# A change to a kernel

A Trainium2 kernel in raw Bass. Each change is traced through the code before it is run; then its result is given, and at the end why.

## The inputs

From the reference program:

~~~python
kernel_name = 'mk_conv_attn_hybrid_d2_conv_nchw512_r2_15d6fb'
~~~

The reference program's inputs, by name, type and shape:

~~~text
x: float32 [4, 256, 32, 32]
L0_conv_Wq: float32 [32, 256]
L0_conv_bq: float32 [32]
L0_conv_Wk: float32 [32, 256]
L0_conv_bk: float32 [32]
L0_conv_Wv: float32 [256, 256]
L0_conv_bv: float32 [256]
L0_conv_alpha: float32 [1]
L1_attn_proxy: float32 [16, 256]
L1_ffn_gate_w: float32 [8, 256]
L1_ffn_w1: float32 [8, 256, 1024]
L1_ffn_b1: float32 [8, 1024]
L1_ffn_w2: float32 [8, 1024, 256]
L1_ffn_b2: float32 [8, 256]
~~~

## The kernel

This version passes the check below. Parts that the changes do not touch are left out, as marked.

~~~python
from contextlib import ExitStack
import concourse.bass as bass
from concourse import mybir
from concourse.alu_op_type import AluOpType as ALU
F32 = mybir.dt.float32
F32R = mybir.dt.float32r
BF16 = mybir.dt.bfloat16
I32 = mybir.dt.int32
U32 = mybir.dt.uint32
ACT = mybir.ActivationFunctionType
AX = mybir.AxisListType
P = 128
B, C, N = 4, 256, 1024
KT = C // P
IT = N // P
NT = B * IT
TOK = B * N
MID = 32
HALF = 512
NP = 16
E, F = 8, 1024
# ... lines 22 to 28 left out
CAP = TOK
# ... lines 30 to 32 left out
COLS = (E * CAP + E * PAIR) // P
CELLS = E * CAP // P
# ... lines 35 to 39 left out
def done(i):
    return i + (CREDIT + 1)
def wait_apart(eng, sem, value):
    eng.wait_ge(sem, value)
# ... lines 44 to 53 left out
class Tokens:
    def __init__(self, keep, sem):
# ... lines 56 to 61 left out
        self.stat_d, self.mv_d, self.inv_d, self.inv_step, self.prods_d = (
            sem("tok_" + n) for n in ("stats", "mean_var", "inv_std", "inv_steps", "products"))
        self.top_d, self.rel_d, self.exp_d, self.total_d, self.weights_d = (
            sem("tok_" + n) for n in ("prod_max", "prod_rel", "prod_exp", "prod_sum", "weights"))
# ... lines 66 to 71 left out
    def products(self, pool, fixed, lo, hi, n):
# ... lines 73 to 81 left out
        pool.tensor_tensor(shift, self.mv[:, lo:hi, 0], fixed.minus_one[:, :].to_broadcast([P, m]), ALU.mult)
        pool.tensor_tensor(inv, self.mv[:, lo:hi, 1], fixed.eps[:, :].to_broadcast([P, m]), ALU.add).then_inc(self.inv_step, 1)
# ... lines 84 to 86 left out
        pool.tensor_tensor(shift, shift, inv, ALU.mult).then_inc(self.inv_step, 1)
        pool.tensor_tensor(prods, prods, wide(inv, NP), ALU.mult)
        pool.wait_ge(self.inv_step, n * 6 + 3)
        pool.tensor_tensor(spare, each(self.sums[:, 0:NP], NP), wide(shift, NP), ALU.mult).then_inc(self.inv_step, 1)
        pool.tensor_tensor(gated, each(self.sums[:, NP:EXT], E), wide(shift, E), ALU.mult)
        pool.wait_ge(self.inv_step, n * 6 + 4)
        pool.tensor_tensor(prods, prods, spare, ALU.add).then_inc(self.prods_d, 1)
        pool.wait_ge(self.prods_d, n + 1)
        pool.tensor_tensor(spare[:, :, 0:E], gates, wide(inv, E), ALU.mult).then_inc(self.inv_step, 1)
        pool.wait_ge(self.inv_step, n * 6 + 5)
        pool.tensor_tensor(gated, gated, spare[:, :, 0:E], ALU.add).then_inc(self.inv_step, 1)
# ... lines 98 to 100 left out
    def relative(self, pool, lo, hi, n):
        pool.wait_ge(self.inv_step, n * 6 + 6)
        pool.wait_ge(self.top_d, n + 1)
        pool.tensor_tensor(self.weights[:, lo:hi, :], self.t[:, lo:hi, C:C + NP],
                           self.top[:, lo:hi].unsqueeze(2).to_broadcast([P, hi - lo, NP]), ALU.subtract).then_inc(self.rel_d, 1)
    def exponential(self, act, lo, hi, n):
        act.wait_ge(self.rel_d, n + 1)
        act.activation(self.weights[:, lo:hi, :], self.weights[:, lo:hi, :], ACT.Exp, scale=float(NP) ** -0.5
                       ).then_inc(self.exp_d, 1)
    def sums_of_weights(self, dve, lo, hi, n):
        total = self.total[:, lo:hi]
        dve.wait_ge(self.exp_d, n + 1)
        dve.tensor_reduce(total, self.weights[:, lo:hi, :], AX.X, ALU.add).then_inc(self.total_d, 1)
        dve.wait_ge(self.total_d, n * 2 + 1)
        dve.reciprocal(total, total).then_inc(self.total_d, 1)
    def whole_weights(self, pool, lo, hi, n):
        weights = self.weights[:, lo:hi, :]
        pool.wait_ge(self.total_d, n * 2 + 2)
        pool.tensor_tensor(weights, weights, self.total[:, lo:hi].unsqueeze(2).to_broadcast([P, hi - lo, NP]),
                           ALU.mult).then_inc(self.weights_d, 1)
# ... lines 121 to 126 left out
def build(nc, x_ch, x_tok, wqk4, bqk4, wv_t, wv, bv, bv_t, alpha, proxy_t, gate_t, w1, b1_t, w2, b2, out):
    wsplit = nc.dram_tensor("wsplit", [E, P, WROW], F32, kind="Internal").ap()
    normed = nc.dram_tensor("normed", [TOK + PAD, XW], F32, kind="Internal").ap()
    with ExitStack() as outer:
        def sem(name):
            return outer.enter_context(nc.semaphore(name))
        def keep(name, shape, dt=F32):
            return outer.enter_context(nc.sbuf_tensor(name, shape, dt))
        tok = Tokens(keep, sem)
# ... lines 136 to 141 left out
        stage_a(nc, sem, tok, wbuf, ident, fixed, xraw, wsplit, normed, proxy_t, gate_t,
# ... lines 143 to 145 left out
        records = keep("records", [P, COLS], I32)
        stage_b(nc, sem, tok, wbuf, wsplit, ident, fixed, xn, tabs, bias1, bias2, records, normed, b1_t, b2, out)
        stage_c(nc, sem, wbuf, ident, tabs, bias1, bias2, records, wsplit, normed, out)
def stage_a(nc, sem, tok, wbuf, ident, fixed, xraw, wsplit, normed, proxy_t, gate_t,
            x_ch, x_tok, wqk4, bqk4, wv_t, wv, bv, bv_t, alpha, w1, w2):
    with ExitStack() as ctx:
        def sb(name, shape, dt=F32):
            return ctx.enter_context(nc.sbuf_tensor(name, shape, dt))
        xh, xl = sb("xh", [P, KT, N], F32R), sb("xl", [P, KT, N], F32R)
        wqh, wql = sb("wqh", [P, KT, P], F32R), sb("wql", [P, KT, P], F32R)
        bqk = sb("bqk", [P, 1])
# ... lines 157 to 159 left out
        qk3 = sb("qk3", [P, 2, N], F32R)
# ... lines 161 to 174 left out
        wv_nat = early(KT * P + KT * VW, [KT, C], "p (k m) -> p k m", k=KT)
        zero_row = early(KT * P + KT * VW + KT * C, [PAD // P, XW], "p (k m) -> p k m", k=PAD // P)
        ps_sc = ctx.enter_context(nc.psum_tensor("ps_sc", [P, N], F32))
        ps_pt = [ctx.enter_context(nc.psum_tensor(f"ps_pt{i}", [P, N], F32)) for i in range(2)]
        ps_o = ctx.enter_context(nc.psum_tensor("ps_o", [P, 2, HALF], F32))
        ps_wide, ps_sums = ps_o[:, 0, 0:KT * EXT], ps_o[:, 1, 0:2 * EXT]
        wqk_in, consts, x_in, tok_in = sem("a_wqk_in"), sem("a_consts"), sem("a_x_in"), sem("a_tok_in")
# ... lines 182 to 188 stand in the diff
        recip = sem("a_recip")
        summed, added = sem("a_summed"), sem("a_added")
        norm_set, zero_ok, padding_out = sem("a_norm_set"), sem("a_zero_row"), sem("a_padding_out")
        w_in, w_hi, w_lo = [sem("a_w1_in"), sem("a_w2_in")], sem("a_w_hi"), sem("a_w_lo")
        w_out = [[sem(f"a_w{part + 1}_out{par}") for part in range(2)] for par in range(2)]
        def images(eng, image):
            with eng.Fori(0, B - 2) as b:
# ... lines 196 to 200 left out
        def _(sp):
# ... lines 202 to 206 left out
            sp.dma_start(bqk[:, :], bqk4).then_inc(consts, 16)
# ... lines 208 to 213 left out
            def load(e, part):
                src = (w1, w2)[part][bass.ds(e, 1)].rearrange("a (k p) f -> p (a k) f", p=P)
                dst = wraw[:, part].rearrange("p (k f) -> p k f", k=(KT, FT)[part])
                sp.dma_start(dst, src).then_inc(w_in[part], 16)
# ... lines 218 to 244 left out
        def _(pool):
# ... lines 246 to 261 left out
            def image(b, more):
                mine = tok.t[:, bass.ds(b * IT, IT), C:CW]
                for ch in range(4):
                    js = slice(2 * ch, 2 * ch + 2)
                    pool.wait_ge(v_hi, done(b * 4 + ch))
                    pool.tensor_copy(mine[:, js, :], vf[:, ch % 2, :, CW:VW])
                    pool.tensor_tensor(vl[:, js, :], vf[:, ch % 2, :, 0:CW], vh[:, js, :].bitcast(F32),
                                       ALU.subtract).then_inc(v_ok, 1)
                static = isinstance(b, int)
                if not more:
                    tok.relative(pool, *BATCHES[0], 0)
                for par in range(2):
                    for part in range(2):
                        if more and (par, part) == (0, 1):
                            pool.wait_ge(x_hi, b + 3)
                            pool.tensor_tensor(xl[:, :, :], xraw[:, :, :], xh[:, :, :].bitcast(F32),
                                               ALU.subtract).then_inc(x_split, 1)
                        if not more and (par, part) == (1, 0):
# ... lines 280 to 283 left out
                        for i in range(PIECES):
                            last = pool.tensor_tensor(wbuf[:, par, at + n + i * m:at + n + (i + 1) * m],
                                                      wraw[:, part, i * m:(i + 1) * m],
                                                      wbuf[:, par, at + i * m:at + (i + 1) * m].bitcast(F32), ALU.subtract)
                        last.then_inc(w_lo, 1)
                        if static and more and (par, part) == (0, 1):
                            tok.products(pool, fixed, *BATCHES[0], 0)
                        if not more and (par, part) == (0, 0):
                            tok.products(pool, fixed, *BATCHES[1], 1)
                        if not more and (par, part) == (0, 1):
                            tok.products(pool, fixed, *BATCHES[2], 2)
                            tok.relative(pool, *BATCHES[1], 1)
                            tok.whole_weights(pool, *BATCHES[0], 0)
                if not more:
                    for n in (1, 2):
                        tok.whole_weights(pool, *BATCHES[n], n)
            images(pool, image)
# ... lines 301 to 307 stand in the diff
                              ).then_inc(x_in, 16)
            def high_qk(b):
                act.wait_ge(qk_mm, done(b))
                act.wait_ge(scored, done(b * IT - 1))
# ... lines 312 to 317 stand in the diff
                    if ch == 0:
                        act.wait_ge(summed, done(b * IT - 1))
                    act.activation(vh[:, 2 * ch:2 * ch + 2, :], vf[:, ch % 2, :, 0:CW], ACT.Copy).then_inc(v_hi, 1)
                def exp_tile(it):
                    act.wait_ge(maxed, done(b * IT + it))
                    act.wait_ge(turned, done(b * IT + it - 2))
                    col = slice(it % 4, it % 4 + 1)
                    act.activation(prob[:, it % 2], ps_sc[:, :], ACT.Exp, bias=negmax[:, col],
                                   accum_out=rowsum[:, col]).then_inc(exped, 1)
                def hi_tile(it):
                    act.wait_ge(turned, done(b * IT + it))
                    act.wait_ge(summed, done(b * IT + it - 2))
                    act.activation(pth[:, it % 2], ps_pt[it % 2].rearrange("p (j i) -> p j i", j=IT),
                                   ACT.Copy).then_inc(pt_hi, 1)
# ... lines 332 to 337 left out
                    act.activation(wbuf[:, par, at + half * n:at + (half + 1) * n], wraw[:, part, half * n:(half + 1) * n],
                                   ACT.Copy).then_inc(w_hi, 1)
                high_v(0)
                exp_tile(0)
                high_v(1)
                high_v(2)
                exp_tile(1)
# ... lines 345 to 355 stand in the diff
                    if not more and it == 1:
                        tok.exponential(act, *BATCHES[0], 0)
                    if not more and it == IT - 2:
                        for n in (1, 2):
                            tok.exponential(act, *BATCHES[n], n)
                    if it == 2 and more:
                        act.wait_ge(x_in, (b + 2) * 16)
                        act.wait_ge(v_mm, done(b * 4 + 3))
                        act.activation(xh[:, :, :], xraw[:, :, :], ACT.Copy).then_inc(x_hi, 1)
                    if it == 6 and more:
# ... lines 366 to 369 left out
            for k in range(KT):
                act.activation(xh[:, k], xraw[:, k], ACT.Copy).then_inc(x_hi, 1)
            act.wait_ge(x_split, 2)
            load_x(1)
            act.wait_ge(consts, 64)
            high_qk(0)
            images(act, image)
# ... lines 377 to 383 stand in the diff
            for k in range(KT):
                last = dve.tensor_copy(bv_wide[:, k, :], bv_col[:, k:k + 1].to_broadcast([P, P]))
            last.then_inc(bv_spread, 1)
            dve.wait_ge(wqk_in, 16)
            dve.tensor_copy(wqh[:, :, :], wq_raw).then_inc(wsm_hi, 1)
            dve.wait_ge(wsm_hi, 1)
            dve.tensor_tensor(wql[:, :, :], wq_raw, wqh[:, :, :].bitcast(F32), ALU.subtract).then_inc(wsm_ok, 1)
            for k in range(KT):
                dve.wait_ge(x_hi, k + 1)
                dve.tensor_tensor(xl[:, k], xraw[:, k], xh[:, k].bitcast(F32), ALU.subtract).then_inc(x_split, 1)
            dve.wait_ge(consts, 64)
            dve.wait_ge(ext_mm, 1)
            dve.tensor_scalar(wv_raw[:, :, C:CW], ps_wide.rearrange("p (k n) -> p k n", k=KT), alb[:, 0:1], None, ALU.mult)
            dve.tensor_scalar(wv_raw[:, :, 0:C], wv_raw[:, :, 0:C], alb[:, 0:1], None, ALU.mult).then_inc(ext_d, 1)
            dve.tensor_copy(tok.sums[:, :], ps_sums[:, 0:EXT])
            dve.tensor_scalar(bvb[:, 0, C:CW], ps_sums[:, EXT:2 * EXT], alb[:, 0:1], None, ALU.mult)
            dve.tensor_scalar(bvb[:, 0, 0:C], bvb[:, 0, 0:C], alb[:, 0:1], None, ALU.mult).then_inc(ext_d, 1)
            dve.wait_ge(ext_d, 2)
            dve.tensor_copy(wvh[:, :, :], wv_raw).then_inc(wsm_hi, 1)
            dve.wait_ge(wsm_hi, 2)
# ... lines 404 to 416 stand in the diff
                    dve.wait_ge(v_ok, done(b * 4 + ch - 2))
                    src = ps_pt[1][:, :].rearrange("p (j c) -> p j c", j=2) if ch % 2 == 0 else ps_o[:, :, :]
                    dve.tensor_tensor(vf[:, ch % 2], src[:, :, 0:VW], bvb[:, :, :].to_broadcast([P, 2, VW]),
                                      ALU.add).then_inc(v_full, 1)
                def max_tile(it):
                    dve.wait_ge(scored, done(b * IT + it))
                    dve.tensor_reduce(negmax[:, it % 4:it % 4 + 1], ps_sc[:, :], AX.X, ALU.max, negate=True).then_inc(maxed, 1)
                def low_tile(it):
                    h = it % 2
                    dve.wait_ge(pt_hi, done(b * IT + it))
                    dve.tensor_tensor(ptl[:, h], ps_pt[h].rearrange("p (j i) -> p j i", j=IT), pth[:, h].bitcast(F32),
                                      ALU.subtract).then_inc(pt_ok, 1)
                def statistics(g):
                    wait_apart(dve, added, done(g))
                    dve.bn_stats(tok.stat[:, bass.ds(g, 1), :].rearrange("p a c -> p (a c)"),
                                 tok.t[:, bass.ds(g, 1), 0:C].rearrange("p a c -> p (a c)")).then_inc(tok.stat_d, 1)
                def routing_weights(it):
                    if more and it < 2:
                        tok.mean_var(dve, it * IT, (it + 1) * IT, 0, it == 1)
                    if more and it == IT - 2:
                        tok.largest(dve, *BATCHES[0], 0)
                    if not more and it == 0:
                        tok.mean_var(dve, *BATCHES[1], 1)
                    if not more and it == EARLY:
                        tok.mean_var(dve, *BATCHES[2], 2)
                        tok.sums_of_weights(dve, *BATCHES[0], 0)
                    if not more and it in (3, 5):
                        n = it // 2
                        tok.largest(dve, *BATCHES[n], n)
                    if not more and it == IT - 1:
# ... lines 447 to 455 left out
                for it in range(IT):
# ... lines 457 to 459 left out
                        max_tile(it + 2)
                    if it:
                        statistics(g - 1)
                    dve.wait_ge(exped, done(g))
                    dve.reciprocal(scale[:, col], rowsum[:, col]).then_inc(recip, 1)
                    if it + 1 < IT:
                        low_tile(it + 1)
# ... lines 467 to 486 stand in the diff
            for s in (qk_mm, v_mm, scored, turned, summed):
                pe.sem_inc(s, CREDIT)
            def extend():
                pg = [wv_raw[:, k, CW:VW] for k in range(KT)]
                pe.wait_ge(ext_in, 64)
                for c in range(KT):
# ... lines 493 to 505 left out
            def project_qk(b):
                pe.wait_ge(x_split, b + 2)
                pe.wait_ge(exped, done(b * IT - 1))
                for n in range(N // HALF):
                    cols = slice(n * HALF, (n + 1) * HALF)
                    for k in range(KT):
                        last = mm3(pe, ps_sc[:, cols], (wqh[:, k], wql[:, k]), (xh[:, k, cols], xl[:, k, cols]),
                                   k == 0, k == KT - 1)
                last.then_inc(qk_mm, 1)
            def image(b, more):
                pe.wait_ge(pt_ok, done(b * IT - 1))
                def project_v(ch):
                    if ch == 1:
                        pe.wait_ge(added, done(b * IT - 1))
                    if ch >= 2:
                        pe.wait_ge(v_full, done(b * 4 + ch - 2))
                    for j in range(2):
                        dst = ps_pt[1][:, j * HALF:j * HALF + VW] if ch % 2 == 0 else ps_o[:, j, 0:VW]
                        rows = slice((2 * ch + j) * P, (2 * ch + j + 1) * P)
                        for k in range(KT):
                            last = mm3(pe, dst, (xh[:, k, rows], xl[:, k, rows]),
                                       (wvh[:, k], wvl[:, k]), k == 0, k == KT - 1)
                    last.then_inc(v_mm, 1)
# ... lines 529 to 534 stand in the diff
                        last = pe.matmul(ps_sc[:, cols], qk3[0:3 * MID, 0, it * P:(it + 1) * P], qk3[0:3 * MID, 1, cols],
                                         start=True, stop=True)
                    last.then_inc(scored, 1)
                def turn(it):
                    pe.wait_ge(exped, done(b * IT + it))
                    pe.wait_ge(pt_ok, done(b * IT + it - 2))
                    if it == 1:
                        pe.wait_ge(v_full, done(b * 4 + 2))
# ... lines 543 to 545 left out
                def weigh(it):
                    pe.wait_ge(pt_ok, done(b * IT + it))
                    pe.wait_ge(added, done(b * IT + it - 2))
# ... lines 549 to 561 left out
                for it in range(IT):
# ... lines 563 to 566 left out
                    if more and it == IT - 2:
# ... lines 568 to 572 left out
def stage_b(nc, sem, tok, wbuf, wsplit, ident, fixed, xn, tabs, bias1, bias2, records, normed, b1_t, b2, out):
    with ExitStack() as ctx:
        def sb(name, shape, dt=F32):
            return ctx.enter_context(nc.sbuf_tensor(name, shape, dt))
        def ps(name, shape):
            return ctx.enter_context(nc.psum_tensor(name, shape, F32))
        KB = 2 * B
        STRIDE = P + 2 * NP
        causal, before, ones = sb("causal", [P, P]), sb("before", [P, P], BF16), sb("ones", [P, P], BF16)
# ... lines 582 to 588 stand in the diff
        prod_t, weight_t = sb("prod_t", [P, 2, P]), sb("weight_t", [P, 2, B, P])
        attn = sb("attn", [P, B, P])
        state = sb("state", [P, 2, XW])
        stat2, mv2 = sb("stat2", [P, B, 6]), sb("mv2", [P, B, 2])
        inv2, shift2 = sb("inv2", [P, B]), sb("shift2", [P, B])
        x2 = sb("x2", [P, 2, B, XW])
        raw_logit, mean_gate, logit = sb("raw_logit", [P, B, E]), sb("mean_gate", [P, B, E]), sb("logit", [P, B, E])
# ... lines 596 to 599 left out
        counts_m = sb("counts_m", [P, E], BF16)
        newly = sb("newly", [P, 2, E])
        rank = sb("rank", [P, B, E])
        hot_rank = sb("hot_rank", [P, 2, B, E])
        place_f, place_i = sb("place_f", [P, KB]), sb("place_i", [P, KB], I32)
        spot_i, spot = sb("spot_i", [P, 2, KB], I32), sb("spot", [P, 2, KB])
        gap, gap_exp, gap_den = sb("gap", [P, B]), sb("gap_exp", [P, B]), sb("gap_den", [P, B])
# ... lines 607 to 613 stand in the diff
        passed, starts, first = sb("passed", [P, PAIRS]), sb("starts", [P, PAIRS]), sb("first", [P, PAIRS])
# ... lines 615 to 621 stand in the diff
            return [sem("b_" + n) for n in names.split()]
        const0, routing_set, zeroed, second_in, biases_in = sems("const0 routing_set zeroed second_in biases_in")
        prep_d, turn_in, turn_mm, turned_d, x1_d = sems("prepared turn_in turn_mm turned x_normed")
        a_mm, state_mm, out_mm, rank_mm, rec_mm = sems("a_mm state_mm out_mm rank_mm rec_mm")
        attn_d, state_d, tok_d, stat2_d, mv2_d, raw_d, mg_d = sems("attn state tok stats2 mean_var2 raw_logit mean_gate")
        logit_d, top_d, gap_d, topid_d, topf_d, hot_d, chose_d, rank_d = sems(
            "logit top gap top_id top_f hot chose rank")
# ... lines 629 to 632 left out
        lane_d, lane_tile_d, lane_part_d, tile_d, cell_d = sems("lane lane_tile lane_part tile_no cell")
# ... lines 634 to 672 left out
        def _(pool):
            for s in (prep_d, turn_in, var2_d, inv2_d, shift2_d, gap2_d, w2_d, hs_d, combined, newly_d, count_d, tile_d):
# ... lines 675 to 693 left out
            def relative_gap(c):
                pool.wait_ge(gap_d, done(c))
                pool.wait_ge(inv2_d, done(c))
                pool.tensor_tensor(gap[:, :], gap[:, :], inv2[:, :], ALU.mult).then_inc(gap2_d, 1)
            def count(c, par):
                pool.wait_ge(chose_d, done(c))
                pool.tensor_tensor(newly[:, :, :], chose[:, par, 0:2], chose[:, par, 2:4], ALU.add).then_inc(newly_d, 1)
                pool.wait_ge(newly_d, done(c * 2))
                pool.tensor_tensor(newly[:, 0, :], newly[:, 0, :], newly[:, 1, :], ALU.add).then_inc(newly_d, 1)
                pool.wait_ge(newly_d, done(c * 2 + 1))
                pool.wait_ge(rank_mm, done(c))
                pool.tensor_tensor(counts_m[:, :], counts_m[:, :], newly[:, 0, :], ALU.add).then_inc(count_d, 1)
            def combine(c, par):
                pool.wait_ge(w1_d, done(c))
                pool.tensor_tensor(share[:, 1, :], gap_exp[:, :], share[:, 0, :], ALU.mult).then_inc(w2_d, 1)
                pool.wait_ge(w2_d, done(c))
                pool.tensor_tensor(hot_share[:, :, :, :], hot[:, par], share[:, :, :].unsqueeze(3).to_broadcast([P, 2, B, E]),
                                   ALU.mult).then_inc(hs_d, 1)
                pool.wait_ge(hs_d, done(c))
                if exists(c - 2):
                    pool.wait_ge(x2_out[par], (c - par) * 8)
# ... lines 715 to 721 stand in the diff
                pool.wait_ge(x2_d, done(c - 1))
                pool.tensor_tensor(shift2[:, :], mv2[:, :, 0], fixed.minus_one[:, :].to_broadcast([P, B]), ALU.mult)
                pool.tensor_tensor(inv2[:, :], mv2[:, :, 1], fixed.eps[:, :].to_broadcast([P, B]), ALU.add).then_inc(var2_d, 1)
                pool.wait_ge(var2_d, done(c))
                pool.tensor_tensor(inv2[:, :], inv2[:, :], fixed.minus_half[:, :].to_broadcast([P, B]), ALU.pow).then_inc(inv2_d, 1)
                pool.wait_ge(inv2_d, done(c))
                pool.tensor_tensor(shift2[:, :], shift2[:, :], inv2[:, :], ALU.mult).then_inc(shift2_d, 1)
# ... lines 729 to 746 left out
            pool.memset(before[:, :], 1.0).then_inc(const0, 1)
            pool.memset(ones[:, :], 1.0)
            pool.wait_ge(const0, 3)
            pool.affine_select(out=causal[:, :], in_=causal[:, :], compare_op=ALU.is_ge, fill=0.0, base=0,
                               pattern=[[1, P]], channel_multiplier=-1).then_inc(routing_set, 1)
            pool.affine_select(out=before[:, :], in_=before[:, :], compare_op=ALU.is_gt, fill=0.0, base=0,
                               pattern=[[1, P]], channel_multiplier=-1)
# ... lines 754 to 760 stand in the diff
                      ).then_inc(routing_set, 1)
            pool.wait_ge(routing_set, 2)
            tok.products(pool, fixed, *BATCHES[LAST], LAST)
            body(-1, 1)
            tok.relative(pool, *BATCHES[LAST], LAST)
            tok.whole_weights(pool, *BATCHES[LAST], LAST)
            for i in range(0, 2):
# ... lines 768 to 770 left out
        def _(act):
            for s in (turned_d, x1_d, gexp_d, x2_d, lane_part_d, lane_tile_d):
                act.sem_inc(s, CREDIT)
            def apply(dst, tiles, inv_std, shift):
                for b in range(B):
                    last = act.activation(dst[:, b, 0:C], tiles[:, b, :], ACT.Identity, bias=shift[:, b:b + 1],
# ... lines 777 to 789 left out
            def evacuate_turned(c, par):
                act.wait_ge(turn_mm, done(c))
                act.wait_ge(out_mm, done(c - 2))
                act.activation(prod_t[:, par], ps_turn[:, 0:P], ACT.Copy)
                for b in range(B):
                    rows = slice(b * 2 * NP, b * 2 * NP + NP)
                    last = act.activation(weight_t[rows, par, b, :], ps_turn[rows, P:2 * P], ACT.Copy)
                last.then_inc(turned_d, 1)
            def number_lanes(c, par):
                act.wait_ge(lane_d, done(c))
                act.wait_ge(rec_mm, done(c - 2))
                act.activation(lane_part[:, par], lane[:, :, :], ACT.Copy, scale=part_id[:, 0:1]).then_inc(lane_part_d, 1)
                act.wait_ge(tile_d, done(c - 1))
                mine = lane[:, :, :].rearrange("p (k b) l -> p b k l", k=2)
                for b in range(B):
                    last = act.activation(lane_tile[:, par].rearrange("p (k b) l -> p b k l", k=2)[:, b], mine[:, b], ACT.Copy,
                                          scale=tile_no[:, b:b + 1])
                last.then_inc(lane_tile_d, 1)
# ... lines 808 to 829 left out
        def _(dve):
# ... lines 831 to 834 left out
            def mask(c):
                dve.wait_ge(a_mm, done(c))
                dve.tensor_tensor(attn[:, :, :], ps_a[:, :].rearrange("p (b t) -> p b t", b=B),
                                  causal[:, :].unsqueeze(1).to_broadcast([P, B, P]), ALU.mult).then_inc(attn_d, 1)
            def grow_state(c, par):
# ... lines 840 to 842 left out
                dve.tensor_tensor(state[:, 1 - par], ps_state[:, 0:XW], state[:, par], ALU.add).then_inc(state_d, 1)
            def add_out(c):
                dve.wait_ge(out_mm, done(c))
                dve.tensor_tensor(raw_logit[:, :, :], ps_out[:, :, C:XW], chunk_of(tok.t[:, :, :], c)[:, :, C + NP:CW],
                                  ALU.add).then_inc(raw_d, 1)
                dve.tensor_tensor(chunk_tiles(tok, c), ps_out[:, :, 0:C], chunk_tiles(tok, c), ALU.add).then_inc(tok_d, 1)
            def read_rank(c):
                dve.wait_ge(rank_mm, done(c))
                dve.tensor_tensor(rank[:, :, :], ps_rank.rearrange("p (b e) -> p b e", b=B),
                                  place0[:, :].unsqueeze(1).to_broadcast([P, B, E]), ALU.add).then_inc(rank_d, 1)
# ... lines 853 to 863 left out
            def logits(c):
                dve.wait_ge(mv2_d, done(c))
                dve.tensor_tensor(mean_gate[:, :, :], tok.sums[:, NP:EXT].unsqueeze(1).to_broadcast([P, B, E]),
                                  mv2[:, :, 0:1].to_broadcast([P, B, E]), ALU.mult).then_inc(mg_d, 1)
                dve.wait_ge(mg_d, done(c))
                dve.tensor_tensor(logit[:, :, :], raw_logit[:, :, :], mean_gate[:, :, :], ALU.subtract).then_inc(logit_d, 1)
            def first_share(c):
                dve.wait_ge(gexp_d, done(c))
                dve.wait_ge(combined, done(c - 1))
                dve.tensor_scalar(gap_den[:, :], gap_exp[:, :], 1.0, None, ALU.add).then_inc(den_d, 1)
                dve.wait_ge(den_d, done(c))
                dve.reciprocal(share[:, 0, :], gap_den[:, :]).then_inc(w1_d, 1)
            def choose(c):
# ... lines 877 to 882 left out
                dve.tensor_tensor(gap[:, :], top[:, :, 1], top[:, :, 0], ALU.subtract).then_inc(gap_d, 1)
# ... lines 884 to 886 left out
            def rank_chosen(c, par):
                dve.wait_ge(rank_d, done(c))
                dve.tensor_tensor(hot_rank[:, :, :, :], hot[:, par], rank[:, :, :].unsqueeze(1).to_broadcast([P, 2, B, E]),
                                  ALU.mult).then_inc(hotrank_d, 1)
            def find_places(c):
                dve.wait_ge(hotrank_d, done(c))
                dve.tensor_reduce(place_f[:, :], hot_rank[:, :, :, :].rearrange("p k b e -> p (k b) e"), AX.X, ALU.add
# ... lines 894 to 905 left out
            def mark_cells(c, par):
                dve.wait_ge(spot_d, done(c))
                dve.wait_ge(lane_tile_d, done(c - 1))
                dve.wait_ge(lane_part_d, done(c - 1))
                for kb in range(KB):
                    last = dve.tensor_scalar(lane[:, kb, :], lane_id[:, :], spot[:, 0, kb:kb + 1], None, ALU.is_equal)
                last.then_inc(lane_d, 1)
                dve.wait_ge(rec_mm, done(c - 2))
                for kb in range(KB):
                    last = dve.tensor_scalar(cell[:, par, kb, :], column_id[:, :], spot[:, 1, kb:kb + 1], None, ALU.is_equal)
                last.then_inc(cell_d, 1)
            def mark(c, par):
# ... lines 918 to 920 left out
                for k in range(2):
                    last = dve.tensor_tensor(hot[:, par, k], expert_id[:, :].unsqueeze(1).to_broadcast([P, B, E]),
                                             top_f[:, :, k:k + 1].to_broadcast([P, B, E]), ALU.is_equal)
                last.then_inc(hot_d, 1)
                dve.wait_ge(hot_d, done(c))
                dve.tensor_tensor(chose[:, par], hot[:, par, 0], hot[:, par, 1], ALU.add).then_inc(chose_d, 1)
# ... lines 927 to 957 left out
            def make_table():
                n = 0
                def then(instruction):
                    nonlocal n
                    n += 1
                    instruction.then_inc(table_step, 1)
                    dve.wait_ge(table_step, n)
# ... lines 965 to 967 left out
                then(dve.tensor_scalar(count_i[:, :], ps_count, float(PAIR - 1), None, ALU.add))
                then(dve.tensor_scalar(tiles_i[:, :], count_i[:, :], PAIR.bit_length() - 1, None, ALU.arith_shift_right))
                then(dve.tensor_scalar(n_tiles[:, :], tiles_i[:, :], 1.0, None, ALU.max))
                then(dve.tensor_tensor_scan(ends[:, :], ones[:, 0:E], n_tiles[:, :], 0.0, ALU.mult, ALU.add))
                dve.tensor_copy(tabs[:, T_TOTAL, 0:1], ends[:, E - 1:E])
                then(dve.tensor_tensor(past[:, :, :], tile_id[:, :].unsqueeze(2).to_broadcast([P, PAIRS, E]),
                                       per_pair(ends[:, :]), ALU.is_ge))
                then(dve.tensor_reduce(passed[:, :], past[:, :, :], AX.X, ALU.add))
                then(dve.tensor_tensor(picked[:, :, :], past[:, :, :], per_pair(n_tiles[:, :]), ALU.mult))
                then(dve.tensor_reduce(starts[:, :], picked[:, :, :], AX.X, ALU.add))
                then(dve.tensor_tensor(starts[:, :], tile_id[:, :], starts[:, :], ALU.subtract))
                then(dve.tensor_scalar(starts[:, :], starts[:, :], float(PAIR // P), None, ALU.mult))
                then(dve.scalar_tensor_tensor(out=tabs[:, T_COLUMN, :], in0=passed[:, :], scalar=float(CAP // P),
                                              in1=starts[:, :], op0=ALU.mult, op1=ALU.add))
                then(dve.tensor_scalar(expert[:, :], passed[:, :], float(E - 1), None, ALU.min))
                dve.tensor_copy(tabs[:, T_EXPERT, :], expert[:, :])
                dve.tensor_scalar(tabs[:, T_NEXT, :], expert[:, :], 1.0, float(E - 1), ALU.add, ALU.min)
# ... lines 985 to 989 left out
                then(dve.tensor_copy(expert_i[:, :], expert[:, :]))
                dve.tensor_scalar(tabs[:, T_BUFFER, :], expert_i[:, :], 1, None, ALU.bitwise_and)
                then(dve.scalar_tensor_tensor(out=tabs[:, T_FIRST, 1:PAIRS], in0=expert[:, 1:PAIRS], scalar=float(E - 1),
                                              in1=first[:, 1:PAIRS], op0=ALU.is_lt, op1=ALU.mult))
            def decode():
                def then(instruction, n):
# ... lines 996 to 1008 stand in the diff
            dve.memset(prod[:, 1], 0.0)
            dve.memset(weight_t[:, 1], 0.0).then_inc(zeroed, 1)
            tok.mean_var(dve, *BATCHES[LAST], LAST)
            dve.memset(counts_m[:, :], 0.0)
            dve.memset(nothing[:, :], 0.0).then_inc(zeroed, 1)
            dve.wait_ge(routing_set, 2)
# ... lines 1015 to 1023 left out
        def _(pe):
            for s in (turn_mm, a_mm, state_mm, out_mm, rank_mm, rec_mm):
                pe.sem_inc(s, CREDIT)
            def turn(c):
# ... lines 1028 to 1031 left out
                pe.transpose(ps_turn[:, 0:P], prod_in[:, :, :].rearrange("p b n -> p (b n)"), ident[:, :])
                pe.transpose(ps_turn[:, P:2 * P], weight_in[:, :, :].rearrange("p b n -> p (b n)"), ident[:, :]
# ... lines 1034 to 1054 left out
            def rank_choices(c, par):
# ... lines 1056 to 1058 left out
                    pe.wait_ge(turned_d, done(c + 2))
                mine = chose[:, par]
                pe.matmul(ps_rank, before[:, :], mine.rearrange("p b e -> p (b e)"), start=True, stop=False)
                for d in range(1, B):
                    pe.matmul(ps_rank[:, d * E:B * E], ones[:, :], mine[:, 0:B - d, :].rearrange("p b e -> p (b e)"),
                              start=False, stop=False)
                for b in range(B):
# ... lines 1066 to 1079 stand in the diff
                    output(i, par)
                if exists(i - 1):
                    rank_choices(i - 1, 1 - par)
                if isinstance(i, int) and i == CH + 1:
                    pe.wait_ge(count_d, done(CH - 1))
                    pe.wait_ge(attn_d, done(CH - 1))
                    pe.matmul(ps_count, ones[:, :], counts_m[:, :], start=True, stop=True).then_inc(counted, 1)
                if exists(i + 1):
                    attend(i + 1, 1 - par)
                if exists(i + 2):
                    turn(i + 2)
                if exists(i - 2):
                    record(i - 2, par)
# ... lines 1093 to 1099 stand in the diff
            middle_and_end(pe, body)
T_EXPERT, T_COLUMN, T_FIRST, T_NEXT, T_BUFFER, T_TOTAL, T_CHANGED = range(7)
def stage_c(nc, sem, wbuf, ident, tabs, bias1, bias2, records, wsplit, normed, out):
    with ExitStack() as ctx:
        def sb(name, shape, dt=F32):
            return ctx.enter_context(nc.sbuf_tensor(name, shape, dt))
        def ps(name, shape):
            return ctx.enter_context(nc.psum_tensor(name, shape, F32))
# ... lines 1108 to 1116 left out
        ps_h = ps("ps_h", [P, BANKS, 2, PAIR])
        ps_x = ps("ps_x", [P, KT, PAIR])
        ps_y = [ps(f"ps_y{i}", [P, 2, C]) for i in range(2)]
        w1_in, w2_in = [sem(f"c_w1_in{par}") for par in range(2)], sem("c_w2_in")
        x_in = [sem(f"c_x_in{i}") for i in range(SLOT)]
        y_out, from_d, to_d = sem("c_y_out"), sem("c_from_row"), sem("c_to_row")
        xt_mm, h_mm, y_mm = sem("c_xt_mm"), sem("c_h_mm"), sem("c_y_mm")
        share_d = sem("c_share")
        xh_d, xl_d, g_d = sem("c_x_high"), sem("c_x_low"), sem("c_g")
        gh_d, gl_d, yb_d, y_d = (sem("c_" + n) for n in ("g_high", "g_low", "yb", "y"))
# ... lines 1127 to 1130 left out
        def steps(eng, body, lo, hi, end):
# ... lines 1132 to 1141 left out
            for u in range(u, end + 1):
# ... lines 1143 to 1151 left out
        def entry(eng, row, u, top):
            return eng.value_load(tabs[0:1, row, bass.ds(u, 1)], min_val=0, max_val=top)
# ... lines 1154 to 1192 left out
        def _(pool):
            for s in (from_d, to_d):
                pool.sem_inc(s, CREDIT)
            def gather(u, slot):
# ... lines 1197 to 1199 left out
                pool.tensor_copy(from_row[:, slot, :], records[:, bass.ds(column, 2)]).then_inc(from_d, 1)
# ... lines 1201 to 1208 left out
            def scatter(u, par):
# ... lines 1210 to 1212 left out
                pool.tensor_copy(to_row[:, par, :], records[:, bass.ds(column, 2)]).then_inc(to_d, 1)
                wait_apart(pool, y_d, done(u))
                wait_apart(pool, to_d, done(u))
                for s in range(2):
                    pool.indirect_dma_start(out=out, out_offset=bass.IndirectOffsetOnAxis(ap=to_row[:, par, s:s + 1], axis=0),
                                            in_=y[:, par, s, :], in_offset=None, compute_op=ALU.add).then_inc(y_out, 16)
# ... lines 1219 to 1230 left out
        def _(act):
# ... lines 1232 to 1237 left out
            def hidden(u):
                e = entry(act, T_EXPERT, u, E - 1)
                for q in range(BANKS):
# ... lines 1241 to 1243 left out
                    for f in (2 * q, 2 * q + 1):
                        last = act.activation(g[:, f, :], ps_h[:, q, f % 2, :], ACT.Gelu_apprx_tanh,
                                              bias=bias1[:, bass.ds(e, 1), f:f + 1].rearrange("p a f -> p (a f)"))
# ... lines 1247 to 1257 left out
        def _(dve):
# ... lines 1259 to 1262 left out
            def x_low(u, slot):
                par = slot % 2
                dve.wait_ge(xh_d, done(u))
                dve.tensor_tensor(xtl[:, par], ps_x[:, :, :], xth[:, par].bitcast(F32), ALU.subtract).then_inc(xl_d, 1)
# ... lines 1267 to 1270 left out
            def split_hidden(u, par, s):
# ... lines 1272 to 1276 left out
                dve.tensor_tensor(gl[:, par, at], g[:, at, :], gh[:, par, at].bitcast(F32), ALU.subtract).then_inc(gl_d, 1)
            def result(u, slot):
# ... lines 1279 to 1281 left out
                dve.tensor_tensor(yb[:, :, :], ps_y[par][:, :, :], bias2[:, bass.ds(e, 1), :].to_broadcast([P, 2, C]),
                                  ALU.add).then_inc(yb_d, 1)
# ... lines 1284 to 1287 left out
                for s in range(2):
                    last = dve.tensor_scalar(y[:, par, s, :], yb[:, s, :], share[:, slot, s:s + 1], None, ALU.mult)
# ... lines 1290 to 1364 left out
def kernel(x, L0_conv_Wq, L0_conv_bq, L0_conv_Wk, L0_conv_bk, L0_conv_Wv, L0_conv_bv, L0_conv_alpha,
# ... lines 1366 to 1390 left out
    for name in INPUTS:
        a = np.ascontiguousarray(laid[name])
        arrays[f"in_{name}"] = a
        args.append(nc.dram_tensor(f"in_{name}", a.shape, mybir.dt.from_np(a.dtype), kind="ExternalInput").ap())
    out = nc.dram_tensor("out_tok", (TOK + PAD, C), F32, kind="ExternalOutput").ap()
# ... lines 1396 to 1398 left out
~~~

## The check

Each version is built for the chip and then run in the instruction-level simulator with its race detector on. The run must end, and the outputs must be finite and agree with the reference within bounds. A version can fail by a data race, a semaphore race, a deadlock, NaN or inf, wrong values, a read of memory that it has not written, or a refusal by the build. The simulator fills memory that was never written with NaN and refuses most reads of bytes that still belong to an earlier tile.

## Change 1, to the kernel above

~~~diff
--- before.py
+++ after.py
@@ -182,7 +182,8 @@
         ext_in, ones_ok, bv_spread, ext_mm, ext_d = sem("a_ext_in"), sem("a_ones"), sem("a_bv_spread"), sem("a_ext_mm"), sem("a_ext")
         ident0, ident_ok, wsm_hi, wsm_ok = sem("a_ident0"), sem("a_ident"), sem("a_wsm_hi"), sem("a_wsm")
         x_hi, x_split = sem("a_x_hi"), sem("a_x_split")
-        qk_mm, qk_hi, qk_ok = sem("a_qk_mm"), sem("a_qk_hi"), sem("a_qk_ok")
+        qk_mm, qk_hi, k_rows, qk_ok = sem("a_qk_mm"), sem("a_qk_hi"), sem("a_k_rows"), sem("a_qk_ok")
+        q_rows = sem("a_q_rows")
         v_mm, v_full, v_hi, v_ok = sem("a_v_mm"), sem("a_v_full"), sem("a_v_hi"), sem("a_v_ok")
         scored, maxed, exped = sem("a_scored"), sem("a_maxed"), sem("a_exped")
         turned, pt_hi, pt_ok = sem("a_turned"), sem("a_pt_hi"), sem("a_pt_ok")
@@ -301,7 +302,7 @@
             pool.wait_ge(padding_out, 16)
         @block.scalar
         def _(act):
-            for s in (exped, pt_hi, qk_hi, v_hi):
+            for s in (exped, pt_hi, qk_hi, k_rows, v_hi):
                 act.sem_inc(s, CREDIT)
             def load_x(b):
                 act.dma_start(xraw[:, :, :], x_ch[bass.ds(b, 1)].rearrange("a (k p) n -> p (a k) n", p=P)
@@ -312,6 +313,8 @@
                 for kind in range(2):
                     at = slice(kind * 2 * MID, (kind + 1) * 2 * MID)
                     act.activation(qk3[at, kind], ps_sc[at, :], ACT.Identity, bias=bqk[at, 0:1]).then_inc(qk_hi, 1)
+                act.activation(qk3[0:2 * MID, 1], ps_sc[2 * MID:4 * MID, :], ACT.Identity, bias=bqk[2 * MID:4 * MID, 0:1]
+                               ).then_inc(k_rows, 1)
             def image(b, more):
                 def high_v(ch):
                     act.wait_ge(v_full, done(b * 4 + ch))
@@ -345,11 +348,12 @@
                 high_v(3)
                 hi_tile(0)
                 for it in range(IT):
-                    if it == 7 and more:
+                    if it == IT - 2 and more:
+                        hi_tile(it + 1)
                         high_qk(b + 1)
                     for n in [it] if more or it < IT - 3 else [[IT - 3, IT - 2], [IT - 1], []][it - (IT - 3)]:
                         weights_high(n)
-                    if it + 1 < IT:
+                    if it + 1 < IT and not (it == IT - 2 and more):
                         hi_tile(it + 1)
                     if it + 2 < IT:
                         exp_tile(it + 2)
@@ -377,7 +381,7 @@
             act.wait_ge(x_in, 16 * (B + 1))
         @block.vector
         def _(dve):
-            for s in (qk_ok, v_full, maxed, pt_ok, recip, added):
+            for s in (qk_ok, q_rows, v_full, maxed, pt_ok, recip, added):
                 dve.sem_inc(s, CREDIT)
             dve.memset(bvb[:, 0, CW:VW], 0.0)
             dve.wait_ge(ext_in, 64)
@@ -404,13 +408,11 @@
             dve.tensor_tensor(wvl[:, :, :], wv_raw, wvh[:, :, :].bitcast(F32), ALU.subtract).then_inc(wsm_ok, 1)
             def low_qk(b, kind):
                 low = slice((kind + 1) * MID, (kind + 2) * MID)
-                src, copies = ((0, (2,)), (3, (0, 1)))[kind]
                 dve.wait_ge(qk_hi, done(b * 2 + kind))
                 dve.scalar_tensor_tensor(out=qk3[low, kind], in0=ps_sc[low, :], scalar=bqk[low, 0:1],
-                                         in1=qk3[low, kind].bitcast(F32), op0=ALU.add, op1=ALU.subtract)
-                for row in copies:
-                    last = dve.tensor_copy(qk3[row * MID:(row + 1) * MID, kind], qk3[src * MID:(src + 1) * MID, kind])
-                last.then_inc(qk_ok, 1)
+                                         in1=qk3[low, kind].bitcast(F32), op0=ALU.add, op1=ALU.subtract).then_inc(qk_ok, 1)
+            def repeat_q(b):
+                dve.tensor_copy(qk3[2 * MID:3 * MID, 0], qk3[0:MID, 0]).then_inc(q_rows, 1)
             def image(b, more):
                 def full_v(ch):
                     dve.wait_ge(v_mm, done(b * 4 + ch))
@@ -467,20 +469,21 @@
                     dve.wait_ge(recip, done(g))
                     if it == 0:
                         wait_apart(dve, tok_in, 16)
-                    if more and it == IT - 1:
-                        low_qk(b + 1, 1)
+                    if more and it == IT - 2:
+                        for kind in range(2):
+                            low_qk(b + 1, kind)
+                        repeat_q(b + 1)
                     dve.wait_ge(summed, done(g))
                     mine = tok.t[:, bass.ds(g, 1), :].rearrange("p a c -> p (a c)")
                     dve.scalar_tensor_tensor(out=mine, in0=ps_o[:, h, 0:CW], scalar=scale[:, col], in1=mine,
                                              op0=ALU.mult, op1=ALU.add).then_inc(added, 1)
-                    if more and it == IT - 2:
-                        low_qk(b + 1, 0)
                     if it == IT - 1:
                         statistics(g)
                     if isinstance(b, int):
                         routing_weights(it)
             low_qk(0, 0)
             low_qk(0, 1)
+            repeat_q(0)
             images(dve, image)
         @block.tensor
         def _(pe):
@@ -529,6 +532,8 @@
                 def score(it):
                     if it == 0:
                         pe.wait_ge(qk_ok, done(b * 2 + 1))
+                        pe.wait_ge(k_rows, done(b))
+                        pe.wait_ge(q_rows, done(b))
                     pe.wait_ge(exped, done(b * IT + it - 1))
                     for n in range(N // HALF):
                         cols = slice(n * HALF, (n + 1) * HALF)
@@ -582,7 +587,7 @@
         expert_id, place0, tile_id = sb("expert_id", [P, E]), sb("place0", [P, E]), sb("tile_id", [P, PAIRS])
         lane_id, column_id = sb("lane_id", [P, P], BF16), sb("column_id", [P, CELLS], BF16)
         part_id, tile_no = sb("part_id", [P, 1]), sb("tile_no", [P, B])
-        padding_id, nothing = sb("padding_id", [P, CELLS]), sb("nothing", [P, 2 * CELLS], BF16)
+        padding_id, nothing = sb("padding_id", [P, CELLS]), sb("nothing", [P, CELLS], BF16)
         prod_in, weight_in = sb("prod_in", [P, B, 2 * NP]), sb("weight_in", [P, B, 2 * NP])
         prod = sb("prod", [P, 2, B * STRIDE])
         inv_shift = sb("inv_shift", [P, 2, 2, B])
@@ -607,7 +612,7 @@
         share, hot_share = sb("share", [P, 2, B]), sb("hot_share", [P, 2, B, E])
         lane, lane_tile = sb("lane", [P, KB, P], BF16), sb("lane_tile", [P, 2, KB, P], BF16)
         lane_part, cell = sb("lane_part", [P, 2, KB, P], BF16), sb("cell", [P, 2, KB, CELLS], BF16)
-        empty, number = sb("empty", [P, CELLS]), sb("number", [P, CELLS])
+        empty = sb("empty", [P, CELLS])
         count_i, tiles_i = sb("count_i", [P, E], I32), sb("tiles_i", [P, E], I32)
         n_tiles, ends = sb("n_tiles", [P, E]), sb("ends", [P, E])
         past, picked = sb("past", [P, PAIRS, E]), sb("picked", [P, PAIRS, E])
@@ -615,7 +620,7 @@
         expert, expert_i = sb("expert", [P, PAIRS]), sb("expert_i", [P, PAIRS], I32)
         ps_out = ps("ps_out", [P, B, HALF])
         ps_a, ps_state = ps("ps_a", [P, HALF]), ps("ps_state", [P, HALF])
-        ps_turn, ps_rec = ps("ps_turn", [P, HALF]), ps("ps_rec", [P, 2 * CELLS])
+        ps_turn, ps_rec = ps("ps_turn", [P, HALF]), ps("ps_rec", [P, HALF])
         ps_rank = ps_turn[:, 2 * P:2 * P + B * E]
         ps_count = ps_a[:, 0:E]
         def sems(names):
@@ -715,7 +720,7 @@
                 pool.tensor_tensor(x2[:, par, :, C:XW], hot_share[:, 0], hot_share[:, 1], ALU.add).then_inc(combined, 1)
             def next_tile(c):
                 wait_apart(pool, lane_tile_d, done(c))
-                pool.tensor_scalar(tile_no[:, :], tile_no[:, :], 1.0, None, ALU.add).then_inc(tile_d, 1)
+                pool.tensor_scalar(tile_no[:, :], tile_no[:, :], float(P), None, ALU.add).then_inc(tile_d, 1)
                 wait_apart(pool, tile_d, done(c))
             def normalise(c):
                 pool.wait_ge(mv2_d, done(c))
@@ -754,7 +759,7 @@
             for dst, pattern, base, channel in (
                     (expert_id[:, :], [[1, E]], 0, 0), (place0[:, :], [[CAP, E]], 0, 0), (tile_id[:, :], [[1, PAIRS]], 0, 0),
                     (lane_id[:, :], [[1, P]], 0, 0), (column_id[:, :], [[1, CELLS]], 0, 0), (part_id[:, :], [[0, 1]], 0, 1),
-                    (tile_no[:, :], [[IT, B]], 1, 0),
+                    (tile_no[:, :], [[IT * P, B]], P, 0),
                     (padding_id[:, :], [[0, CELLS // 2], [P, 2]], TOK + P, 1)):
                 pool.iota(dst, pattern=pattern, base=base, channel_multiplier=channel, allow_small_or_imprecise_dtypes=True)
             pool.iota(records[:, CELLS:COLS], pattern=[[0, (COLS - CELLS) // 2], [P, 2]], base=TOK, channel_multiplier=1
@@ -996,13 +1001,10 @@
                     instruction.then_inc(decode_step, 1)
                     dve.wait_ge(decode_step, n)
                 dve.wait_ge(rec_mm, done(CH - 1))
-                then(dve.tensor_copy(number[:, :], ps_rec[:, CELLS:2 * CELLS]), 1)
-                dve.scalar_tensor_tensor(out=empty[:, :], in0=ps_rec[:, 0:CELLS], scalar=0.0, in1=padding_id[:, :],
-                                         op0=ALU.is_equal, op1=ALU.mult)
-                then(dve.scalar_tensor_tensor(out=number[:, :], in0=ps_rec[:, 0:CELLS], scalar=float(P), in1=number[:, :],
-                                              op0=ALU.mult, op1=ALU.add), 2)
-                then(dve.scalar_tensor_tensor(out=records[:, 0:CELLS], in0=number[:, :], scalar=float(P), in1=empty[:, :],
-                                              op0=ALU.subtract, op1=ALU.add), 3)
+                then(dve.scalar_tensor_tensor(out=empty[:, :], in0=ps_rec[:, 0:CELLS], scalar=0.0, in1=padding_id[:, :],
+                                              op0=ALU.is_equal, op1=ALU.mult), 1)
+                then(dve.scalar_tensor_tensor(out=records[:, 0:CELLS], in0=ps_rec[:, 0:CELLS], scalar=float(P),
+                                              in1=empty[:, :], op0=ALU.subtract, op1=ALU.add), 2)
             dve.memset(prod[:, 0], 0.0).then_inc(zeroed, 1)
             dve.memset(weight_t[:, 0], 0.0).then_inc(zeroed, 1)
             dve.memset(state[:, 0], 0.0).then_inc(zeroed, 1)
@@ -1066,14 +1068,14 @@
                     last = pe.matmul(ps_rank[:, b * E:(b + 1) * E], ones[:, :], counts_m[:, :], start=False, stop=b == B - 1)
                 last.then_inc(rank_mm, 1)
             def record(c, par):
-                pe.wait_ge(lane_tile_d, done(c))
                 pe.wait_ge(lane_part_d, done(c))
                 pe.wait_ge(cell_d, done(c))
                 for kb in range(KB):
+                    pe.matmul(ps_rec[:, 0:CELLS], lane_part[:, par, kb, :], cell[:, par, kb, :], start=False, stop=False)
+                pe.wait_ge(lane_tile_d, done(c))
+                for kb in range(KB):
                     end = isinstance(c, int) and c == CH - 1 and kb == KB - 1
-                    pe.matmul(ps_rec[:, 0:CELLS], lane_tile[:, par, kb, :], cell[:, par, kb, :], start=False, stop=False)
-                    last = pe.matmul(ps_rec[:, CELLS:2 * CELLS], lane_part[:, par, kb, :], cell[:, par, kb, :],
-                                     start=False, stop=end)
+                    last = pe.matmul(ps_rec[:, 0:CELLS], lane_tile[:, par, kb, :], cell[:, par, kb, :], start=False, stop=end)
                 last.then_inc(rec_mm, 1)
             def body(i, par):
                 if exists(i):
@@ -1093,7 +1095,7 @@
             for i in range(-2, 2):
                 if i == 1:
                     pe.wait_ge(zeroed, 5)
-                    pe.matmul(ps_rec[:, :], nothing[:, 0:P], nothing[:, :], start=True, stop=False)
+                    pe.matmul(ps_rec[:, 0:CELLS], nothing[:, 0:P], nothing[:, :], start=True, stop=False)
                 if i == 1:
                     pe.wait_ge(routing_set, 2)
                 body(i, i % 2)
~~~

### Trace

1. The hunks, in the diff's order:
   - `k_rows` and `q_rows` semaphores are added. `k_rows` gets credit on ACT and `q_rows` gets credit on DVE.
   - `high_qk` gains a third activation, from `ps_sc[64:128]` to `qk3[0:64, 1]`.
   - ACT's `high_qk(b + 1)` moves from `it == 7` to `it == 6`, behind `hi_tile(7)`.
   - DVE's `low_qk` loses its copies, and `repeat_q` copies q rows 0:32 to 64:96. All three calls now sit at `it == 6`, before the wait on `summed`.
   - `score(0)` waits on two more semaphores.
   - In stage B, `nothing` is halved, `number` is dropped, `ps_rec` becomes `[P, HALF]`, and `tile_no` counts in steps of P.
   - `decode` has two steps. `record` sums both matmul sets into `ps_rec[:, 0:CELLS]`, and the opening zero matmul covers 256 columns.

2. Contents of `qk3`. Before, q rows held high (0:32), low (32:64) and a copy of high (64:96). K rows held copies of high from 96:128 at 0:32 and 32:64, and low at 64:96. Now the third activation fills k rows 0:64 from PSUM rows 64:128 with `bqk[64:128]`. The old code took low K from group 2 and high K from group 3, so both groups hold K. The new rows are again high, high, low. `score` reads `qk3[0:3 * MID]`, and every one of those rows is written: q by ACT, low and `repeat_q`; k by the third activation and low. The values hold.

3. Is the third activation legal? Input and bias both start at partition 64 and the output starts at 0, with 64 partitions each. The starts are quadrant-aligned, and each operand takes its partitions from dim 0. ScalarE reads PSUM and writes SBUF, which the Trainium skill's PSUM page allows for that engine.

4. Can these writes overtake image b's scores? `high_qk(b + 1)` waits `scored >= done((b + 1) * IT - 1)`, and the third activation is behind that wait on ACT. DVE's writes wait on `qk_hi`, incremented later still. For b = 0 the count is done(7), which is all eight scores. The write-after-read case closes.

5. Counts. Each image gives `qk_hi` 2, `qk_ok` 2, `k_rows` 1 and `q_rows` 1. Before the loop, the calls for image 0 raise the last two to CREDIT + 1 = done(0). Image 1 raises them to done(1), and the last image to done(3). `score(0)` waits `qk_ok` at done(1), done(3), and finally done(7). `repeat_q` has no wait of its own, but `low_qk(b, 0)` before it on DVE waited for the ACT write of rows 0:64. Its source 0:32 and its destination 64:96 are both disjoint from the low rows, so there is no same-engine read of fresh DVE data.

6. Can the move to `it == 6` deadlock? ACT at 6 runs `hi_tile(7)`, needing `turned` 7 and `summed` 5. `exp_tile(7)` was issued at `it == 5`. `turn(7)` needs `exped` 7 and `pt_ok` 5. `weigh(5)` needs `pt_ok` 5 and `added` 3. DVE at 6 passes `low_tile(7)`, which needs `pt_hi` 7, and that precedes `high_qk` on ACT. DVE then waits `qk_hi`, hence `qk_mm`, hence `project_qk(b + 1)`. That needs all eight `exped` and the `x_split` made by the pool after ACT's `it == 2` copy. `weigh(6)`, if it comes first on PE, needs `pt_ok` 6 and `added` 4, both past. The pool's split also needs the image's `v_hi` counts and the weight pieces before (0,1), whose highs ACT issues early. PE's loop order is partly left out, but no printed wait before the projection needs `added` 6. No cycle is found.

7. Reuse of `ps_sc`. `score(0)` of the next image overwrites it. Its readers are the two `qk_hi` activations, the third activation and the two lows. `qk_ok` covers the lows and, through them, the first activations; `k_rows` covers the third. All reads finish first.

8. Do ACT and DVE share a PSUM bank and quadrant? `low_qk(b, 1)` reads `ps_sc[64:96]` once the second activation ends. The third activation reads `ps_sc[64:128]` from then on, and nothing orders the two. Both span N = 1024 fp32, two banks, including quadrant 2. The PSUM page of the Trainium skill counts two reads by different engines in one bank × quadrant as a collision on the chip. So this is a real hazard on silicon. As memory accesses, however, neither writes: no byte depends on their order, and in the simulator both return the same data. Whether its detector counts a pair of reads is not shown by the printed lines. Before the change, the overlap of low 0 with activation 1 was in different quadrants, so it says nothing here. This place stays open as the main doubt.

9. Record values. `tile_no` starts at 128 + b·1024 and grows by 128 per chunk. For b = 3, c = 7 it is 3072 + 1024 = 4096. Every multiple of 128 up to 32·128 is exact in bf16, as is the partition number 0 to 127. The sum 128·(tile + 1) + p is never 0 for a filled cell, and minus P it gives the token. An empty cell yields 0 − 128 + `padding_id`, whose base is TOK + 128, hence TOK + its lane offset. This matches the old result.

10. Accumulation in `ps_rec`. CELLS = 8·4096/128 = 256, so `[P, 2 * CELLS]` and `[P, HALF]` are both one 2 KiB bank. The start matmul clears the bank's bits and writes zeros in columns 0:256 from `nothing[:, 0:CELLS]`, set bits included. Every later matmul adds there. The upper half is unwritten and `decode` no longer reads it. `nothing[:, 0:P]` still fits 256 columns.

11. Order in `record`. Part matmuls wait `lane_part_d` and `cell_d`; tile matmuls wait `lane_tile_d`. `rec_mm` follows both sets, so the buffers' reuse wait on done(c − 2) covers both. `next_tile` still waits `lane_tile_d` before changing the scale, and ACT still waits `tile_d`.

12. `decode`. Step 1 writes `empty`, and `then` waits for 1 before step 2 reads it. Each instruction has one PSUM tensor input. Numbering 1, 2 matches two increments; no printed line waits for 3. SBUF shrinks overall.

13. Weighing. Contents, counts, reuse and progress all close. The riskiest new access is the third activation's read of `ps_sc[64:128]`. For data it is closed by `pe.wait_ge(k_rows, done(b))` before the overwrite. Its unordered pairing with DVE's read of quadrant 2 could draw a bank-conflict report, which is the only serious route to failure. With reads on both sides, a pass is the slightly likelier forecast.

Verdict before the run: it passes the check (chance of passing: 60 in 100).

### Result

The version failed with a data race.

~~~text
PsumBankConflict: PSUM bank conflict (core 0): DVE READ(ps_sc) and the earlier Activation READ(ps_sc) both use PSUM bank 0, partitions 64-95, and nothing orders them: the earlier instruction is Activation instruction #7 and engine DVE is only synchronized with Activation instructions through #6.
Prior Instruction I-418 : ACT Activation out=[dt.float32r@qk3_set+1024:[[2048, 64], [1, 1024]]] in=[dt.float32@ps_sc_set+65536:[[1024, 64], [1, 1024]], dt.float32@bqk_set+64:[[1, 64], [1, 1]], 1, 0] func=ActivationFunctionType.Identity  update:S[a_k_rows]++1
Current Instruction I-771 : DVE TensorScalarPtr wait:S[a_qk_hi]>=4 out=[dt.float32r@qk3_set+132096:[[2048, 32], [1, 1024]]] in=[dt.float32@ps_sc_set+65536:[[1024, 32], [1, 1024]], dt.float32@bqk_set+64:[[1, 32], [1, 1]], dt.float32@qk3_set+132096:[[2048, 32], [1, 1024]]] op0=AluOpType.add reverse0=False op1=AluOpType.subtract reverse1=False apply_transpose=False is_tensor_scalar_addr=False is_scalar_tensor_tensor=True is_tensor_tensor_scan=False negate_second_output=False  update:S[a_qk_ok]++1
~~~

## Trying a fix

Step 8 found this pairing: `low_qk(0, 1)`, I-771, waits only `a_qk_hi>=4`, which covers Activation through #6. The third activation, #7 (I-418), still reads `ps_sc` bank 0, partitions 64-95, and signals `a_k_rows`. DVE's second low needs that count as well.

~~~diff
--- before.py
+++ after.py
@@ -410,4 +410,6 @@
                 low = slice((kind + 1) * MID, (kind + 2) * MID)
                 dve.wait_ge(qk_hi, done(b * 2 + kind))
+                if kind == 1:
+                    dve.wait_ge(k_rows, done(b))
                 dve.scalar_tensor_tensor(out=qk3[low, kind], in0=ps_sc[low, :], scalar=bqk[low, 0:1],
                                          in1=qk3[low, kind].bitcast(F32), op0=ALU.add, op1=ALU.subtract).then_inc(qk_ok, 1)
~~~

`k_rows` rises once per image on completion of the third activation, so `done(b)` orders both banks' reads before the second low. Low 0 reads partitions 32-63, apart from 64-127, and needs no extra wait. ACT has no wait between the three activations, so the new wait adds no cycle. The remaining risk is a hidden fault in the left-out PE loop order or in stage B's merged `ps_rec`; the printed values and counts there hold. Chance of passing: 87 in 100.

The patched version passed the check.

The run confirms that waiting for `k_rows` before the second low clears the reported pair, and no further fault appeared in this check; it was not run on a chip. The patch cures the fault by real order. It gives up the overlap of `low_qk(b, 1)` with the third activation. `pe.wait_ge(k_rows, done(b))` is now implied by the wait on `qk_ok`. The stage B hunks passed only together with the rest.

## Why change 1 failed

Two engines that use one PSUM bank and the same 32-partition quadrant must be ordered, even when both only read; the rule is on the Trainium skill's PSUM page, and the check enforces it. Before the change, ACT had no later read of `ps_sc` beside the second low until the next scores, and the first low shared no quadrant with the second activation.

The result on a chip could be wrong too: that page reports that a ScalarE read meeting a VectorE read in one bank and quadrant raises `PSUM_COLLISION` and mostly returns wrong data. Not run on a chip.

The trace in hindsight. Step 8 found the exact pair and cited the skill's rule that two reads collide. It then left the place open because "neither writes", and step 13 forecast a pass on "With reads on both sides". The unchecked assumption was that the check would follow data dependence and not the chip's bank rule. With the skill naming read against read as an error, a bank conflict was the stronger forecast.

Step 8 is right that the old overlap "says nothing here", because the old code had no such pair in one quadrant. Step 7's cover of the overwrite holds, but it orders PE after the readers and not the readers against each other. Step 5's counts hold, and the patched version relies on the same `k_rows` count, done(b) for image b.

To carry over. When a change adds a PSUM access, compare its bank and 32-partition quadrants with every access by another engine that nothing orders against it. Look first at those that an earlier semaphore increment on the same engine releases. On trn2 two reads can collide too.
